# A change to a kernel

A Trainium2 kernel in raw Bass. Each change is traced through the code before it is run; then its result is given, and at the end why.

## The inputs

The reference program's inputs, by name, type and shape:

~~~text
x: float32 [8, 100, 2048]
ctx_4096: float32 [8, 722, 2048]
g_xattn: float32 [1]
g_ffn: float32 [1]
L0_ffn_qweight: int32 [2048, 1536]
L0_ffn_weight_scale: float32 [2048, 1]
L0_ffn_weight_zero_point: float32 [2048, 1]
L0_ffn_bias: float32 [2048]
~~~

## The kernel

This version passes the check below. Parts that the changes do not touch are left out, as marked.

~~~python
from contextlib import ExitStack
import concourse.bass as bass
from concourse import mybir
F32 = mybir.dt.float32
F32R = mybir.dt.float32r
F16 = mybir.dt.float16
I32 = mybir.dt.int32
U16 = mybir.dt.uint16
ALU = mybir.AluOpType
ACT = mybir.ActivationFunctionType
AX = mybir.AxisListType
EPS = 1e-5
X_SCALE = 256.0
BIAS16 = 1024 + 32
def flamingo_block(nc, x, ctx_in, g_xattn, g_ffn, qweight, wscale, wzero, wbias, out):
    B, R, D = x.shape
    K = ctx_in.shape[1]
    N, WP = qweight.shape
    P = 128
    CH = D // P
    GW = K // 2
    assert K % 2 == 0 and GW <= 512 and R <= P
    ROWS = [P, P, GW - 2 * P] * 2
    FIRST = [0, P, 2 * P, GW, GW + P, GW + 2 * P]
    NT = len(ROWS)
    NCH = D // 512
    G4 = D // 4
    LAST = B - 1
    RING = 5
    HALVED = 5
    PAIRS = 3
    ORDER = [0, 1, 2, 5, 3, 4]
    LAST_ORDER = [0, 1, 5, 3, 2, 4]
    AHEAD = 3
    MW = GW + GW % 2
    NB = N // 512
    MT = -(-B * R // P)
    MROWS = [min(P, B * R - m * P) for m in range(MT)]
    RT = 4
    EARLY = (LAST * R) // P
    TAIL = MROWS[-1]
    STRIPS = P // 32
    assert TAIL <= 32 and CH % STRIPS == 0 and EARLY == MT - 2
    with ExitStack() as stack:
        def sb(name, shape, dt=F32):
            return stack.enter_context(nc.sbuf_tensor(name, shape, dt))
        def psum(name, shape):
            return stack.enter_context(nc.psum_tensor(name, shape, F32))
        def sem(name):
            return stack.enter_context(nc.semaphore(name))
        x1_dram = nc.dram_tensor("x1_scratch", (B, R, D), F32, kind="Internal").ap()
        rows_dram = nc.dram_tensor("rows_scratch", (B * R, D), F32, kind="Internal").ap()
        rs_dram = nc.dram_tensor("rs_scratch", (B * R, 1), F32, kind="Internal").ap()
        x1_rows = x1_dram.rearrange("b r d -> (b r) d")
        out_rows = out.rearrange("b r n -> (b r) n")
# ... lines 56 to 60 left out
        xa = sb("xa", [P, D])
        xres = [sb(f"xres{k}", [P, D]) for k in range(2)]
        E = sb("E", [P, 2, GW])
# ... lines 64 to 69 left out
        mr = sb("mr", [P, 2, 2])
        ln = sb("ln", [P, 2, 4])
        half = sb("half", [P, 1])
        soft = sb("soft", [P, 2, 4])
        shift = sb("shift", [P, 2])
        rsum = sb("rsum", [P, 2])
        rneg = sb("rneg", [P, 2])
        rs_all = sb("rs_all", [P, MT])
        gates = sb("gates", [P, 2])
        tg = sb("tg", [P, 3])
        with ExitStack() as attention:
            vhi, vlo = (attention.enter_context(nc.sbuf_tensor(name, [P, PAIRS, D], F32R)) for name in ("vhi", "vlo"))
        late = sb("late", [P, 2 * PAIRS, D])
        def region(par, t, n=1):
            return raw[:, par, t:t + n, :].rearrange("p t d -> p (t d)")
        wraw = [region(0, 2 * k)[:, 0:WP].bitcast(I32) for k in range(2)]
        unp = [region(0, 1)[:, k * 1024:(k + 1) * 1024].bitcast(U16).rearrange("p (j g) -> p j g", j=4) for k in range(2)]
        WT = [region(0, 4, 2).bitcast(F16).rearrange("p (c n) -> p c n", c=CH),
              region(1, 3, 2).bitcast(F16).rearrange("p (c n) -> p c n", c=CH)]
        wn = [xa[:, k * 1024:(k + 1) * 1024].bitcast(F16) for k in range(2)]
        parts = E[:, :, :].rearrange("p g k -> p (g k)")[:, 0:512]
        scB, bB, cB = (late[:, k, :] for k in range(3))
        xrow = [xa[:, :], region(1, 2)]
        XROW = [(0, 0), (0, 1), (1, 0), (0, 2), (1, 1), (0, 3), (1, 2)]
        xT = [b.bitcast(F16).rearrange("p (h c r) -> p h c r", h=2, c=CH)
              for b in (region(0, 3), region(1, 0), region(1, 1), late[:, 4, :], region(1, 5), xres[LAST % 2][:, :])] + [xT_tail]
        x1t = [late[:, 3, k * 512:(k + 1) * 512] for k in range(4)]
        ot = [late[:, 5, k * 512:(k + 1) * 512] for k in range(4)]
        S = psum("S", [P, 2, 512])
        pv = [psum(f"pv{n}", [P, 512]) for n in range(NCH)]
        T = [psum(f"T{k}", [P, 512]) for k in range(2)] + pv[0:2]
        ACC = [S[:, 0, :], S[:, 1, :]] + [b[:, :] for b in pv]
        NA = len(ACC)
# ... lines 103 to 116 left out
        s_out = [sem(f"s_out{k}") for k in range(4)]
# ... lines 118 to 122 left out
        s_free = [sem(f"s_free{k}") for k in range(4)]
        s_pad = sem("s_pad")
        s_qhi = sem("s_qhi")
        s_khi = sem("s_khi")
        s_scores = sem("s_scores")
        s_nmax = sem("s_nmax")
        s_exp = sem("s_exp")
        s_rcp = sem("s_rcp")
        s_coef = sem("s_coef")
        s_pvt = sem("s_pvt")
        s_pv = sem("s_pv")
        s_x1 = sem("s_x1")
        s_stat = [sem(f"s_stat{k}") for k in range(2)]
        s_aggr = [sem(f"s_aggr{k}") for k in range(2)]
        s_var = sem("s_var")
        s_pow = sem("s_pow")
        s_nt = sem("s_nt")
        s_rstd = [sem(f"s_rstd{k}") for k in range(2)]
        s_q = sem("s_q")
        s_shift = sem("s_shift")
# ... lines 143 to 156 left out
        s_parts = sem("s_parts")
        s_wn = sem("s_wn")
        s_wt = [sem(f"s_wt{k}") for k in range(RT)]
        s_y = sem("s_y")
        s_acc = sem("s_acc")
        s_e1 = sem("s_e1")
        s_e2 = sem("s_e2")
        s_mul = sem("s_mul")
        s_o = sem("s_o")
        FILL = {}
        fills = [0] * len(T)
        def fill(kind, i, n, first=0):
            for f in range(first, first + n):
                k = f % 4 if kind == "S" or kind == "q" and i < 2 else f % 2
                FILL[kind, i, f] = k, fills[k]
                fills[k] += 1
# ... lines 173 to 198 left out
        def bank(kind, i, f):
            return FILL[kind, i, f]
        def w_tiles_after(nb, m):
            if m == 4 and nb + 2 < NB:
                return [(nb + 2) * RT]
            if m < RT - 1 and 1 <= nb < NB - 1:
                return [(nb + 1) * RT + m + 1]
            return []
        def batches_for(m):
            return -(-min(B * R, (m + 1) * P) // R)
        def halved(b):
            return HALVED if b < LAST else PAIRS
        def lo_made(eng, b, t):
            eng.wait_ge(s_vlo, b * HALVED + t + 1)
        def x1_stored(eng, n):
            for k in range(2):
                eng.wait_ge(s_x1out[k], 16 * len(range(k, n, 2)))
        block = stack.enter_context(nc.Block())
        @block.sync
        def _(sp):
            def load_ctx(b, t):
                sp.dma_start(raw[0:ROWS[t], b % 2, t, :], ctx_in[b, FIRST[t]:FIRST[t] + ROWS[t], :]).then_inc(s_raw[b % 2][t], 16)
            def used(b, t):
                if t < halved(b):
                    lo_made(sp, b, t)
                    if b == 0:
                        sp.wait_ge(s_scores, 1)
                else:
                    sp.wait_ge(s_pvt, b + 1)
            def next_x(b):
                k, u = bank("q", b - 1, 3)
                sp.wait_ge(s_turned[k], u + 1)
                sp.dma_start(xa[0:R, :], x[b]).then_inc(s_xa, 16)
            def next_xres(i):
                if i >= 2:
                    sp.wait_ge(s_rowsout, 16 * (i - 1))
                sp.dma_start(xres[i % 2][0:R, :], x[i]).then_inc(s_xres[i % 2], 16)
            def x1_out(i):
                sp.wait_ge(s_x1, i * NCH + NCH)
                sp.dma_start(x1_dram[i], xres[i % 2][0:R, :]).then_inc(s_x1out[i % 2], 16)
            def rows_out(i):
                sp.wait_ge(s_rows, i + 1)
                src = xres[i % 2 if i < LAST else 1 - i % 2]
                sp.dma_start(rows_dram[i * R:(i + 1) * R, :], src[0:R, :]).then_inc(s_rowsout, 16)
            def piece(c):
                return slice(c * 512, (c + 1) * 512)
            for c in range(NCH):
                sp.dma_start(xa[0:R, piece(c)], x[0, :, piece(c)]).then_inc(s_xa0[c], 16)
            for g in range(2):
                for c in range(NCH):
# ... lines 249 to 272 left out
            def load_w(n):
                if n >= 2:
                    sp.wait_ge(s_u, n - 1)
                sp.dma_start(wraw[n % 2], qweight[n * P:(n + 1) * P, :]).then_inc(s_w[n % 2], 16)
            def load_rows(m):
                if m == 0:
                    k, u = bank("q", LAST, 3)
                    sp.wait_ge(s_turned[k], u + 1)
                elif XROW[m][1]:
                    k, u = bank("x", XROW.index((XROW[m][0], XROW[m][1] - 1)), 3)
                    sp.wait_ge(s_turned[k], u + 1)
                sp.wait_ge(s_rowsout, 16 * batches_for(m))
                k, u = XROW[m]
                sp.dma_start(xrow[k][0:MROWS[m], :], rows_dram[m * P:m * P + MROWS[m], :]).then_inc(s_xrow[k], 16)
            def load_x1(j):
                nb, m = divmod(j, MT)
                r = MROWS[m]
                if nb == 0 and m == EARLY:
                    x1_stored(sp, B)
                if j >= 4:
                    sp.wait_ge(s_o, j - 3)
                sp.dma_start(x1t[j % 4][0:r, :], x1_rows[m * P:m * P + r, nb * 512:(nb + 1) * 512]).then_inc(s_x1t[j % 4], 16)
            load_rows(0)
            x1_out(LAST - 2)
# ... lines 297 to 313 left out
            load_w(RT + 1)
            sp.wait_ge(s_pv, B * NCH)
            sp.dma_start(scB, wscale.rearrange("n o -> (n o)").partition_broadcast(P)).then_inc(s_scB, 16)
            sp.dma_start(bB, wbias.partition_broadcast(P)).then_inc(s_bB, 16)
            sp.dma_start(cB, wzero.rearrange("n o -> (n o)").partition_broadcast(P)).then_inc(s_cB, 16)
            load_rows(4)
            sp.wait_ge(s_rsout, 16 * LAST)
            sp.dma_start(rs_all[:, 0:EARLY], rs_dram[0:EARLY * P, :].rearrange("(m p) o -> p (m o)", p=P),
                         allow_slow_non_contiguous=True).then_inc(s_rsin[0], 16)
            x1_stored(sp, LAST)
            for j in range(4):
# ... lines 325 to 329 left out
            load_rows(5)
            load_rows(6)
            sp.wait_ge(s_rsout, 16 * B)
            for k in range(EARLY, MT):
                sp.dma_start(rs_all[0:MROWS[k], k:k + 1], rs_dram[k * P:k * P + MROWS[k], :],
                             allow_slow_non_contiguous=True).then_inc(s_rsin[1], 16)
            for nb in range(NB):
                for m in range(MT):
                    j = nb * MT + m
                    r = MROWS[m]
                    sp.wait_ge(s_o, j + 1)
                    sp.dma_start(out_rows[m * P:m * P + r, nb * 512:(nb + 1) * 512], ot[j % 4][0:r, :]).then_inc(s_out[j % 4], 16)
                    if j + 4 < NB * MT:
                        load_x1(j + 4)
                    if nb == 0 and m in (1, 3):
                        load_w(2 * RT + m // 2)
                    for n in w_tiles_after(nb, m):
                        if n + 2 < NB * RT:
                            load_w(n + 2)
            for k in range(4):
                sp.wait_ge(s_out[k], 16 * len(range(k, NB * MT, 4)))
        @block.gpsimd
        def _(pool):
            pool.memset(ident[:, :], 0.0).then_inc(s_id0, 1)
            pool.memset(ident16[:, :], 0.0).then_inc(s_id0, 1)
            pool.memset(half[:, :], -0.5).then_inc(s_half, 1)
            pool.wait_ge(s_id0, 2)
# ... lines 357 to 365 left out
            done = [0]
            def rstd(k, b):
                q = done[0]
                done[0] += 1
                vt, y0, a, c = (ln[0:R, k, i:i + 1] for i in range(4))
                to = X_SCALE if k else 1.0
                pool.wait_ge(s_aggr[k], b + 1)
                pool.tensor_scalar(vt, mr[0:R, k, 1:2], EPS, None, ALU.add).then_inc(s_var, 1)
                pool.wait_ge(s_var, q + 1)
                pool.tensor_tensor(y0, vt, half[0:R, :], ALU.pow).then_inc(s_pow, 1)
                pool.wait_ge(s_pow, q + 1)
                pool.tensor_tensor(a, y0, y0, ALU.mult).then_inc(s_nt, 1)
                pool.wait_ge(s_nt, q * 4 + 1)
                pool.tensor_tensor(a, a, vt, ALU.mult).then_inc(s_nt, 1)
                pool.wait_ge(s_nt, q * 4 + 2)
                pool.tensor_scalar(c, a, -0.5 * to, 1.5 * to, ALU.mult, ALU.add).then_inc(s_nt, 1)
                pool.wait_ge(s_nt, q * 4 + 3)
                pool.tensor_tensor(mr[0:R, k, 1:2], y0, c, ALU.mult).then_inc(s_nt, 1)
                pool.wait_ge(s_nt, q * 4 + 4)
                pool.tensor_tensor(a, mr[0:R, k, 0:1], mr[0:R, k, 1:2], ALU.mult).then_inc(s_shift, 1)
                pool.wait_ge(s_shift, q + 1)
                pool.tensor_scalar(shift[0:R, k:k + 1], a, -1.0, None, ALU.mult).then_inc(s_rstd[k], 1)
            def context_lo(b, t):
                r = ROWS[t]
                pool.wait_ge(s_vhi, b * HALVED + t + 1)
                k = (b * HALVED + t) % PAIRS
                pool.tensor_tensor(vlo[0:r, k, :], raw[0:r, b % 2, t, :], vhi[0:r, k, :].bitcast(F32),
                                   ALU.subtract).then_inc(s_vlo, 1)
            def rs_out(i):
                pool.wait_ge(s_rows, i + 1)
                if i >= 2:
                    pool.wait_ge(s_rsout, 16 * (i - 1))
                pool.tensor_scalar(rneg[0:R, i % 2:i % 2 + 1], rsum[0:R, i % 2:i % 2 + 1], -1.0, None, ALU.mult).then_inc(s_rs, 1)
                pool.wait_ge(s_rs, i + 1)
                if i >= 1:
                    pool.wait_ge(s_rsout, 16 * i)
                pool.dma_start(rs_dram[i * R:(i + 1) * R, :], rneg[0:R, i % 2:i % 2 + 1]).then_inc(s_rsout, 16)
            rstd(0, 0)
            rstd(0, 1)
            pool.wait_ge(s_q, NCH + 1)
            for t in range(PAIRS):
                context_lo(0, t)
# ... lines 408 to 424 left out
        def _(act):
            def copied(kind, i, f, dst, src, **how):
                k, u = bank(kind, i, f)
                act.wait_ge(s_turned[k], u + 1)
                act.activation(dst, src(T[k]), ACT.Copy, **how).then_inc(s_free[k], 1)
            def queries(b, fills=range(4)):
                for f in fills:
                    k, u = bank("q", b, f)
                    act.wait_ge(s_turned[k], u + 1)
                    act.activation(qT[:, 0, 4 * f:4 * f + 4, :], T[k][:, 0:4 * R].rearrange("p (c r) -> p c r", r=R),
                                   ACT.Copy).then_inc(s_qhi, 1)
            def keys_hi(b, between):
                for f in range(2 * CH):
                    if f in between:
                        between[f]()
                    k, u = bank("S", b, f)
                    act.wait_ge(s_turned[k], u + 1)
                    act.activation(khi[:, (b * 2 * CH + f) % RING, 0:GW], T[k][:, 0:GW], ACT.Copy).then_inc(s_khi, 1)
            def context_hi(b, t):
                n = b * HALVED + t
                if n >= PAIRS:
                    was, tile = divmod(n - PAIRS, HALVED)
                    if tile == ORDER[-1]:
                        act.wait_ge(s_pv, was * NCH + NCH)
                    else:
                        act.wait_ge(s_vused, was * (HALVED - 1) + tile + 1)
                act.activation(vhi[0:ROWS[t], n % PAIRS, :], raw[0:ROWS[t], b % 2, t, :], ACT.Copy).then_inc(s_vhi, 1)
            def ln1_norm(b):
                act.wait_ge(s_rstd[0], b + 1)
                act.activation(xa[0:R, :], xa[0:R, :], ACT.Identity, bias=shift[0:R, 0:1], scale=mr[0:R, 0, 1:2]).then_inc(s_q, 1)
            def ln2_norm(b):
                act.wait_ge(s_rstd[1], b + 1)
                if b < LAST:
                    act.wait_ge(s_x1out[b % 2], 16 * (b // 2) + 16)
                else:
                    act.wait_ge(s_rowsout, 16 * LAST)
                if b >= 2:
                    act.wait_ge(s_rs, b - 1)
                dst = xres[b % 2 if b < LAST else 1 - b % 2]
                act.activation(dst[0:R, :], xres[b % 2][0:R, :], ACT.Identity, bias=shift[0:R, 1:2], scale=mr[0:R, 1, 1:2],
                               accum_out=rsum[0:R, b % 2:b % 2 + 1]).then_inc(s_rows, 1)
            def exps(b):
                if b >= 1:
                    k, u = bank("P", b - 1, 1)
                    act.wait_ge(s_turned[k], u + 1)
                act.wait_ge(s_nmax, b + 1)
                act.activation(E[0:R, :, :], S[0:R, :, 0:GW], ACT.Exp, bias=soft[0:R, b % 2, 0:1],
                               accum_out=soft[0:R, b % 2, 1:2]).then_inc(s_exp, 1)
            def probs(b):
                k, u = bank("P", b, 0)
                act.wait_ge(s_turned[k], u + 1)
                act.activation(ph[:, 0, 0:2, :], T[k][:, 0:2 * R].rearrange("p (t r) -> p t r", r=R), ACT.Copy)
                act.activation(ph[0:ROWS[2], 0, 2, :], T[k][0:ROWS[2], 2 * R:3 * R], ACT.Copy).then_inc(s_phi, 1)
                k, u = bank("P", b, 1)
                act.wait_ge(s_turned[k], u + 1)
                if b >= 1:
                    act.wait_ge(s_pv, b * NCH)
                src = T[k][:, 0:2 * R].rearrange("p (t r) -> p t r", r=R)
                if b < LAST:
                    act.activation(pT[0:ROWS[5], :], T[k][0:ROWS[5], 2 * R:3 * R], ACT.Copy)
                    act.activation(ph[:, 0, 3:5, :], src, ACT.Copy).then_inc(s_phi, 1)
                else:
                    act.activation(E[:, :, 0:R], src, ACT.Copy).then_inc(s_phi, 1)
            def rows_hi(m, half):
                if m == 5:
                    x1_stored(act, B)
                r = MROWS[m]
                for f in (2 * half, 2 * half + 1):
                    k, u = bank("x", m, f)
                    act.wait_ge(s_turned[k], u + 1)
                    act.activation(xT[m][:, 0, 4 * f:4 * f + 4, :], T[k][:, :].rearrange("p (c r) -> p c r", r=r),
                                   ACT.Copy).then_inc(s_hi, 1)
            def tail_hi():
                k, u = bank("x", MT - 1, 0)
                act.wait_ge(s_turned[k], u + 1)
                act.activation(xT[MT - 1][:, 0, :, :], T[k][:, :].rearrange("p (c r) -> p c r", r=TAIL), ACT.Copy).then_inc(s_hi, 1)
            def weights(n):
                nb, rt = divmod(n, RT)
                for f in range(2):
                    copied("W", n, f, WT[nb % 2][:, 8 * f:8 * f + 8, rt * P:(rt + 1) * P],
                           lambda t: t[:, :].bitcast(F16).rearrange("p (c n) -> p c n", n=P), bias=-float(BIAS16))
            def weights_exact(n):
                if n >= 2 * RT + 2:
                    act.wait_ge(s_wt[(n - 2) % RT], 16 * ((n - 2) // RT - 1))
                act.wait_ge(s_u, n + 1)
                act.activation(wn[n % 2], unp[n % 2].rearrange("p j g -> p (j g)").bitcast(F16), ACT.Copy,
                               bias=-float(BIAS16)).then_inc(s_wn, 1)
            def weights_turned(n):
                nb, rt = divmod(n, RT)
                act.wait_ge(s_y, (nb - 1) * MT)
                act.wait_ge(s_wn, n - 2 * RT + 1)
                act.dma_start_transpose(WT[nb % 2][:, :, rt * P:(rt + 1) * P], wn[n % 2]).then_inc(s_wt[rt], 16)
            def strips(nb):
                if nb >= 1:
                    act.wait_ge(s_y, nb * MT)
                act.wait_ge(s_strips, nb + 1)
                act.activation(parts, ACC[(nb * MT + MT - 1) % NA][:, :], ACT.Copy).then_inc(s_parts, 1)
            queries(0)
            keys_hi(0, {17: lambda: context_hi(0, 0), 22: lambda: context_hi(0, 1), 27: lambda: context_hi(0, 2)})
            queries(1)
            act.dma_start(xa[0:R, :], x[2]).then_inc(s_xa, 16)
            exps(0)
            act.wait_ge(s_gate, 32)
# ... lines 528 to 585 left out
        @block.vector
        def _(dve):
            def stats_piece(k, b, src, c):
                dve.bn_stats(stats[0:R, k, c, :], src[0:R, c * 512:(c + 1) * 512]).then_inc(s_stat[k], 1)
            def mean_and_variance(k, b):
                dve.wait_ge(s_stat[k], b * NCH + NCH)
                if b >= 1:
                    dve.wait_ge(s_rows if k else s_q, b if k else NCH + b - 1)
                dve.bn_aggr(mr[0:R, k, :], stats[0:R, k, :, :].rearrange("p a b -> p (a b)")).then_inc(s_aggr[k], 1)
            def ln1_stats(b, c):
                if b == 0:
                    dve.wait_ge(s_xa0[c], 16)
                elif c == 0:
                    dve.wait_ge(s_xa, 16 * b)
                stats_piece(0, b, xa, c)
                if c == NCH - 1:
                    mean_and_variance(0, b)
            def ln1_norm(b):
                dve.wait_ge(s_rstd[0], b + 1)
                for p in [xa[0:R, c * 512:(c + 1) * 512] for c in range(NCH)] if b == 0 else [xa[0:R, :]]:
                    dve.tensor_scalar(p, p, mr[0:R, 0, 0:1], mr[0:R, 0, 1:2], ALU.subtract, ALU.mult).then_inc(s_q, 1)
            def row_max(b):
                dve.wait_ge(s_scores, b + 1)
                dve.tensor_reduce(soft[0:R, b % 2, 0:1], S[0:R, :, 0:GW], AX.XY, ALU.max, negate=True).then_inc(s_nmax, 1)
            def coef(b):
                dve.wait_ge(s_exp, b + 1)
                dve.reciprocal(soft[0:R, b % 2, 2:3], soft[0:R, b % 2, 1:2]).then_inc(s_rcp, 1)
                if b == 0:
                    dve.wait_ge(s_tanh, 1)
                dve.wait_ge(s_rcp, b + 1)
                dve.tensor_scalar(soft[0:R, b % 2, 3:4], soft[0:R, b % 2, 2:3], tg[0:R, 0:1], None, ALU.mult).then_inc(s_coef, 1)
            def residual(i):
                dve.wait_ge(s_xres[i % 2], 16 * (i // 2) + 16)
                dve.wait_ge(s_coef, i + 1)
                for n in range(NCH):
                    dve.wait_ge(s_pv, i * NCH + n + 1)
                    piece = xres[i % 2][0:R, n * 512:(n + 1) * 512]
                    dve.scalar_tensor_tensor(out=piece, in0=pv[n][0:R, :], scalar=soft[0:R, i % 2, 3:4], in1=piece,
                                             op0=ALU.mult, op1=ALU.add).then_inc(s_x1, 1)
            def ln2_stats(i):
                dve.wait_ge(s_x1, i * NCH + NCH)
                for c in range(NCH):
                    stats_piece(1, i, xres[i % 2], c)
                mean_and_variance(1, i)
            def probs_lo(b):
# ... lines 631 to 634 left out
                dve.tensor_tensor(ph[0:ROWS[2], 1, 2, :], T[k][0:ROWS[2], 2 * R:3 * R], ph[0:ROWS[2], 0, 2, :].bitcast(F32),
                                  ALU.subtract).then_inc(s_free[k], 1)
                k, u = bank("P", b, 1)
                dve.wait_ge(s_phi, 2 * b + 2)
# ... lines 639 to 641 left out
                dve.tensor_tensor(ph[:, 1, 3:5, :], T[k][:, 0:2 * R].rearrange("p (t r) -> p t r", r=R),
                                  ph[:, 0, 3:5, :].bitcast(F32), ALU.subtract).then_inc(s_free[k], 1)
            def rows_lo(m, half):
                r = MROWS[m]
                for f in (2 * half, 2 * half + 1):
                    k, u = bank("x", m, f)
                    dve.wait_ge(s_hi, 4 * m + f + 1)
                    hi, lo = (xT[m][:, h, 4 * f:4 * f + 4, :] for h in range(2))
                    dve.tensor_tensor(lo, T[k][:, :].rearrange("p (c r) -> p c r", r=r), hi, ALU.subtract).then_inc(s_free[k], 1)
            def tail_lo():
                k, u = bank("x", MT - 1, 0)
                dve.wait_ge(s_hi, 4 * (MT - 1) + 1)
                hi, lo = (xT[MT - 1][:, h, :, :] for h in range(2))
                dve.tensor_tensor(lo, T[k][:, :].rearrange("p (c r) -> p c r", r=TAIL), hi, ALU.subtract).then_inc(s_free[k], 1)
            def unpack_piece(n, k):
                p = wraw[n % 2].bitcast(U16).rearrange("p (g w h) -> p g w h", w=3, h=2)
# ... lines 658 to 675 left out
            def unpack(n):
                for k in range(5):
                    unpack_piece(n, k)
            def scale_and_bias():
                dve.wait_ge(s_scB, 16)
                dve.tensor_scalar(scB, scB, tg[:, 2:3], None, ALU.mult).then_inc(s_k, 1)
                dve.wait_ge(s_bB, 16)
                dve.tensor_scalar(bB, bB, tg[:, 1:2], None, ALU.mult).then_inc(s_consts, 1)
            def shares():
                dve.wait_ge(s_cB, 16)
                dve.wait_ge(s_k, 1)
                dve.scalar_tensor_tensor(out=cB, in0=cB, scalar=32.0, in1=scB, op0=ALU.subtract, op1=ALU.mult).then_inc(s_consts, 1)
            def before(j):
                nb, m = divmod(j, MT)
                r, cols, t = MROWS[m], slice(nb * 512, (nb + 1) * 512), x1t[j % 4]
                if j == 0:
                    dve.wait_ge(s_consts, 2)
                    dve.wait_ge(s_rsin[0], 16)
                if nb == 0 and m == EARLY:
                    dve.wait_ge(s_rsin[1], 16 * (MT - EARLY))
                dve.wait_ge(s_x1t[j % 4], 16 * (j // 4) + 16)
                dve.scalar_tensor_tensor(out=t[0:r, :], in0=cB[0:r, cols], scalar=rs_all[0:r, m:m + 1], in1=t[0:r, :],
                                         op0=ALU.mult, op1=ALU.add).then_inc(s_e1, 1)
                dve.wait_ge(s_e1, j + 1)
                dve.tensor_tensor(t[0:r, :], t[0:r, :], bB[0:r, cols], ALU.add).then_inc(s_e2, 1)
            def after(j):
                nb, m = divmod(j, MT)
                r, cols, o = MROWS[m], slice(nb * 512, (nb + 1) * 512), ot[j % 4]
                if j >= 4:
                    dve.wait_ge(s_out[j % 4], 16 * (j // 4))
                dve.wait_ge(s_y, j + 1)
                dve.tensor_tensor(o[0:r, :], ACC[j % NA][0:r, :], scB[0:r, cols], ALU.mult).then_inc(s_mul, 1)
                dve.wait_ge(s_mul, j + 1)
                dve.wait_ge(s_e2, j + 1)
                dve.tensor_tensor(o[0:r, :], o[0:r, :], x1t[j % 4][0:r, :], ALU.add).then_inc(s_o, 1)
            def queries_lo(b, fills=range(4)):
                for f in fills:
                    k, u = bank("q", b, f)
                    dve.wait_ge(s_qhi, 4 * b + f + 1)
                    dve.tensor_tensor(qT[:, 1, 4 * f:4 * f + 4, :], T[k][:, 0:4 * R].rearrange("p (c r) -> p c r", r=R),
                                      qT[:, 0, 4 * f:4 * f + 4, :].bitcast(F32), ALU.subtract).then_inc(s_free[k], 1)
            def keys_lo(b, between):
                for f in range(2 * CH):
                    if f in between:
                        between[f]()
                    k, u = bank("S", b, f)
                    slot = (b * 2 * CH + f) % RING
                    dve.wait_ge(s_khi, b * 2 * CH + f + 1)
                    dve.tensor_tensor(klo[:, slot, 0:GW], T[k][:, 0:GW], khi[:, slot, 0:GW].bitcast(F32),
                                      ALU.subtract).then_inc(s_free[k], 1)
            dve.memset(khi[:, :, GW:MW].bitcast(F32), 0.0).then_inc(s_pad, 1)
            dve.memset(klo[:, :, GW:MW].bitcast(F32), 0.0).then_inc(s_pad, 1)
            def pieces_of(b, first, step):
                return {first + step * c: lambda c=c: ln1_stats(b, c) for c in range(NCH)}
            def first_coef():
                coef(0)
                dve.tensor_scalar(tg[:, 2:3], tg[:, 1:2], 1.0 / X_SCALE, None, ALU.mult).then_inc(s_tg, 1)
                dve.wait_ge(s_tg, 1)
            for c in range(NCH):
                ln1_stats(0, c)
            ln1_norm(0)
            queries_lo(0)
            keys_lo(0, pieces_of(1, 21, 2))
            ln1_norm(1)
            queries_lo(1)
            row_max(0)
            for i in range(LAST):
# ... lines 743 to 805 left out
        def _(pe):
            def turn(kind, i, f, blocks):
                k, u = bank(kind, i, f)
                if u >= 1:
                    pe.wait_ge(s_free[k], u)
                for dst, src, n in blocks:
                    last = pe.transpose(dst(T[k]), src, ident[0:n, 0:n])
                last.then_inc(s_turned[k], 1)
            def written(kind, i, f):
                k, u = bank(kind, i, f)
                pe.wait_ge(s_free[k], u + 1)
            def at(j, width, r=P):
                return lambda t: t[0:r, j * width:(j + 1) * width]
            def queries(b, fills=range(4)):
                for f in fills:
                    if b == 0:
                        pe.wait_ge(s_q, f + 1)
                    elif f == 0:
                        pe.wait_ge(s_q, b + NCH)
                    turn("q", b, f, [(at(j, R), xa[0:R, (4 * f + j) * P:(4 * f + j + 1) * P], R) for j in range(4)])
            def scores(b, between={}):
                for f in range(2 * CH + AHEAD):
                    if f in between:
                        between[f]()
                    if f < 2 * CH:
# ... lines 831 to 836 left out
                        if b >= 2 and f in (2, 3):
                            pe.wait_ge(s_x1, (b - 2) * NCH + f - 1)
                        turn("S", b, f, [(lambda s, t=t: s[:, t * P:t * P + ROWS[t]],
                                          raw[0:ROWS[t], b % 2, 3 * g + t, c * P:(c + 1) * P], ROWS[t]) for t in range(3)])
                    if f >= AHEAD:
# ... lines 842 to 844 left out
                        if e == 0:
                            if b >= 1:
                                pe.wait_ge(s_exp, b)
                            for d in range(2, 4):
                                written("q", b, d)
                        pe.wait_ge(s_khi, b * 2 * CH + e + 1)
                        for h in range(2):
                            pe.matmul(S[0:R, g, 0:MW], qT[:, h, c, :], khi[:, slot, :], start=(c == 0 and h == 0), stop=False)
                        written("S", b, e)
                        last = pe.matmul(S[0:R, g, 0:MW], qT[:, 0, c, :], klo[:, slot, :], start=False, stop=(c == CH - 1))
                last.then_inc(s_scores, 1)
            def probs(b):
                pe.wait_ge(s_exp, b + 1)
                for f in range(2):
                    turn("P", b, f, [(at(t, R, ROWS[t]), E[0:R, f, t * P:t * P + ROWS[t]], R) for t in range(3)])
            def attend(b, between={}):
                seen = set()
                for o, t in enumerate(ORDER if b < LAST else LAST_ORDER):
# ... lines 863 to 871 left out
                    if t < halved(b):
                        lo_made(pe, b, t)
                        k = (b * HALVED + t) % PAIRS
                        for a, (p, v) in enumerate(((0, vhi), (0, vlo), (1, vhi))):
                            if p == 1:
                                written("P", b, f)
                            for n in range(NCH):
                                if first and a == 0 and b >= 1:
                                    pe.wait_ge(s_x1, (b - 1) * NCH + n + 1)
                                last = pe.matmul(pv[n][0:R, :], ph[0:r, p, t, :], v[0:r, k, n * 512:(n + 1) * 512],
                                                 start=(first and a == 0), stop=(final and a == 2))
                                if final and a == 2:
                                    last.then_inc(s_pv, 1)
                        if not final:
                            last.then_inc(s_vused, 1)
                    else:
                        if t == 5:
                            written("P", b, f)
                        p = pT[0:r, :] if t == 5 else E[0:r, t - 3, 0:R]
                        for n in range(NCH):
                            last = pe.matmul(pv[n][0:R, :], p, raw[0:r, b % 2, t, n * 512:(n + 1) * 512],
                                             start=False, stop=final)
                            if final:
                                last.then_inc(s_pv, 1)
                        if t == 5:
                            last.then_inc(s_pvt, 1)
            def normed(m, fills):
                r = MROWS[m]
                if 0 in fills:
                    pe.wait_ge(s_xrow[XROW[m][0]], 16 * XROW[m][1] + 16)
                for f in fills:
                    n = 512 // r
                    turn("x", m, f, [(at(j, r), xrow[XROW[m][0]][0:r, 4 * gb * P + q:4 * (gb + 1) * P:4], r)
                                     for j in range(n) for q, gb in [divmod(n * f + j, G4 // P)]])
            def weights(n):
                pe.wait_ge(s_u, n + 1)
                for f in range(2):
                    k, u = bank("W", n, f)
                    pe.wait_ge(s_free[k], u)
                    for c in range(8 * f, 8 * f + 8):
                        q, gb = divmod(c, G4 // P)
                        last = pe.transpose(T[k][:, :].bitcast(F16)[:, (c % 8) * P:(c % 8 + 1) * P],
                                            unp[n % 2][:, q, gb * P:(gb + 1) * P].bitcast(F16), ident16[:, :])
                    last.then_inc(s_turned[k], 1)
            def multiply(nb, m, between={}):
                j = nb * MT + m
                r = MROWS[m]
                if m == 0:
                    for f in range(2):
                        if nb < 2:
                            written("W", nb * RT + RT - 1, f)
                    if nb >= 2:
                        for k in range(RT):
                            pe.wait_ge(s_wt[k], 16 * (nb - 1))
                if nb == 0:
                    for f in (2, 3):
                        written("x", m, f)
                if j < 2:
                    pe.wait_ge(s_exp, B)
                elif j < NA:
                    pe.wait_ge(s_x1, LAST * NCH + j - 1)
                else:
                    pe.wait_ge(s_mul, j - NA + 1)
                for c in range(CH):
                    if c in between:
                        between[c]()
                    for h in range(2):
                        last = pe.matmul(ACC[j % NA][0:r, :], xT[m][:, h, c, :], WT[nb % 2][:, c, :],
                                         start=(c == 0 and h == 0), stop=(c == CH - 1 and h == 1))
                last.then_inc(s_y, 1)
            def multiply_tail(nb):
                j = nb * MT + MT - 1
                if nb == 0:
                    written("x", MT - 1, 0)
                pe.wait_ge(s_mul, j - NA + 1)
                for c in range(0, CH, STRIPS):
                    for h in range(2):
                        for k in range(STRIPS):
                            last = pe.matmul(ACC[j % NA][32 * k:32 * k + TAIL, :], xT[MT - 1][:, h, c + k, :],
                                             WT[nb % 2][:, c + k, :], start=(c == 0 and h == 0),
                                             stop=(c == CH - STRIPS and h == 1), tile_position=(0, 32 * k))
                last.then_inc(s_strips, 1)
            def add_strips(nb):
                j = nb * MT + MT - 1
                pe.wait_ge(s_parts, nb + 1)
                pe.matmul(ACC[j % NA][0:TAIL, :], fold[:, 0:TAIL], parts, start=True, stop=True).then_inc(s_y, 1)
            pe.wait_ge(s_id, 2)
            pe.wait_ge(s_fold, 1 + STRIPS)
            pe.wait_ge(s_pad, 2)
            queries(0)
# ... lines 962 to 974 left out
            multiply(0, 3, {8: lambda: weights(RT + 2)})
            multiply(0, 4, {3: lambda: normed(5, (0, 1)), 8: lambda: normed(5, (2, 3)), 13: lambda: normed(6, (0,))})
            multiply_tail(0)
            multiply(0, 5, {8: lambda: weights(RT + 3)})
            add_strips(0)
            for nb in range(1, NB):
                for m in range(MT):
                    if m == MT - 2:
                        multiply_tail(nb)
                    if m < MT - 1:
                        multiply(nb, m)
                    else:
                        add_strips(nb)
_INS = ["x", "ctx_4096", "g_xattn", "g_ffn", "L0_ffn_qweight", "L0_ffn_weight_scale", "L0_ffn_weight_zero_point", "L0_ffn_bias"]
def kernel(**inputs):
    import numpy as np
    import concourse.bacc as bacc
    from concourse.bass_utils import run_bass_kernel_spmd
    nc = bacc.Bacc("TRN2", target_bir_lowering=False, num_devices=1)
    arrays, args = {}, []
    for name in _INS:
        a = np.ascontiguousarray(inputs[name])
        arrays[f"in_{name}"] = a
        args.append(nc.dram_tensor(f"in_{name}", a.shape, mybir.dt.from_np(a.dtype), kind="ExternalInput").ap())
    shape = np.asarray(inputs["x"]).shape
    args.append(nc.dram_tensor("out_y", shape, F32, kind="ExternalOutput").ap())
    flamingo_block(nc, *args)
    r = run_bass_kernel_spmd(nc, [arrays], core_ids=[0])
    return r.results[0]["out_y"]
~~~

## The check

Each version is built for the chip and then run in the instruction-level simulator with its race detector on. The run must end, and the outputs must be finite and agree with the reference within bounds. A version can fail by a data race, a semaphore race, a deadlock, NaN or inf, wrong values, a read of memory that it has not written, or a refusal by the build. The simulator fills memory that was never written with NaN and refuses most reads of bytes that still belong to an earlier tile. The race detector takes semaphore waits and drains, with what follows from them, as order. Queue order serves between TensorE's matmuls and transposes, except in the row-tile case below; on another engine it does not order a compute instruction's write after an earlier compute instruction's read, whatever the distance. It also counts as data races, when nothing orders them, two engines on one PSUM bank and 32-partition quadrant, reads included; two matmuls from different row tiles of one tiling mode into one bank and quadrant; and two Pool instructions in which different Q7 cores both read or both write the same 16 partitions, the cores being counted from each operand's start partition. A wait on an engine's compute instruction covers its earlier compute instructions. Most reads of SBUF or PSUM bytes last written under another tensor's name are refused, padding included.

## Change 1, to the kernel above

~~~diff
--- before.py
+++ after.py
@@ -76,6 +76,7 @@
         rneg = sb("rneg", [P, 2])
         rs_all = sb("rs_all", [P, MT])
         gates = sb("gates", [P, 2])
+        scale0 = sb("scale0", [P, 1])
         tg = sb("tg", [P, 3])
         with ExitStack() as attention:
             vhi, vlo = (attention.enter_context(nc.sbuf_tensor(name, [P, PAIRS, D], F32R)) for name in ("vhi", "vlo"))
@@ -126,6 +127,7 @@
         s_khi = sem("s_khi")
         s_scores = sem("s_scores")
         s_nmax = sem("s_nmax")
+        s_max0 = sem("s_max0")
         s_exp = sem("s_exp")
         s_rcp = sem("s_rcp")
         s_coef = sem("s_coef")
@@ -163,6 +165,7 @@
         s_e2 = sem("s_e2")
         s_mul = sem("s_mul")
         s_o = sem("s_o")
+        s_last = sem("s_last")
         FILL = {}
         fills = [0] * len(T)
         def fill(kind, i, n, first=0):
@@ -204,6 +207,9 @@
             if m < RT - 1 and 1 <= nb < NB - 1:
                 return [(nb + 1) * RT + m + 1]
             return []
+        def tile(j):
+            nb, p = divmod(j, MT)
+            return nb, p if nb < NB - 1 or p < MT - 2 else 2 * MT - 3 - p
         def batches_for(m):
             return -(-min(B * R, (m + 1) * P) // R)
         def halved(b):
@@ -285,7 +291,7 @@
                 k, u = XROW[m]
                 sp.dma_start(xrow[k][0:MROWS[m], :], rows_dram[m * P:m * P + MROWS[m], :]).then_inc(s_xrow[k], 16)
             def load_x1(j):
-                nb, m = divmod(j, MT)
+                nb, m = tile(j)
                 r = MROWS[m]
                 if nb == 0 and m == EARLY:
                     x1_stored(sp, B)
@@ -333,9 +339,8 @@
             for k in range(EARLY, MT):
                 sp.dma_start(rs_all[0:MROWS[k], k:k + 1], rs_dram[k * P:k * P + MROWS[k], :],
                              allow_slow_non_contiguous=True).then_inc(s_rsin[1], 16)
-            for nb in range(NB):
-                for m in range(MT):
-                    j = nb * MT + m
+            for j in range(NB * MT - 1):
+                    nb, m = tile(j)
                     r = MROWS[m]
                     sp.wait_ge(s_o, j + 1)
                     sp.dma_start(out_rows[m * P:m * P + r, nb * 512:(nb + 1) * 512], ot[j % 4][0:r, :]).then_inc(s_out[j % 4], 16)
@@ -346,8 +351,15 @@
                     for n in w_tiles_after(nb, m):
                         if n + 2 < NB * RT:
                             load_w(n + 2)
+            j = NB * MT - 1
+            nb, m = tile(j)
+            for h in range(2):
+                sp.wait_ge(s_o, j + 1 + h)
+                sp.dma_start(out_rows[m * P:m * P + MROWS[m], nb * 512 + 256 * h:nb * 512 + 256 * h + 256],
+                             ot[j % 4][0:MROWS[m], 256 * h:256 * h + 256]).then_inc(s_last, 16)
             for k in range(4):
-                sp.wait_ge(s_out[k], 16 * len(range(k, NB * MT, 4)))
+                sp.wait_ge(s_out[k], 16 * len(range(k, NB * MT - 1, 4)))
+            sp.wait_ge(s_last, 32)
         @block.gpsimd
         def _(pool):
             pool.memset(ident[:, :], 0.0).then_inc(s_id0, 1)
@@ -369,6 +381,7 @@
                 done[0] += 1
                 vt, y0, a, c = (ln[0:R, k, i:i + 1] for i in range(4))
                 to = X_SCALE if k else 1.0
+                dst = mr[0:R, k, 1:2] if (k, b) != (0, 0) else scale0[0:R, :]
                 pool.wait_ge(s_aggr[k], b + 1)
                 pool.tensor_scalar(vt, mr[0:R, k, 1:2], EPS, None, ALU.add).then_inc(s_var, 1)
                 pool.wait_ge(s_var, q + 1)
@@ -380,9 +393,9 @@
                 pool.wait_ge(s_nt, q * 4 + 2)
                 pool.tensor_scalar(c, a, -0.5 * to, 1.5 * to, ALU.mult, ALU.add).then_inc(s_nt, 1)
                 pool.wait_ge(s_nt, q * 4 + 3)
-                pool.tensor_tensor(mr[0:R, k, 1:2], y0, c, ALU.mult).then_inc(s_nt, 1)
+                pool.tensor_tensor(dst, y0, c, ALU.mult).then_inc(s_nt, 1)
                 pool.wait_ge(s_nt, q * 4 + 4)
-                pool.tensor_tensor(a, mr[0:R, k, 0:1], mr[0:R, k, 1:2], ALU.mult).then_inc(s_shift, 1)
+                pool.tensor_tensor(a, mr[0:R, k, 0:1], dst, ALU.mult).then_inc(s_shift, 1)
                 pool.wait_ge(s_shift, q + 1)
                 pool.tensor_scalar(shift[0:R, k:k + 1], a, -1.0, None, ALU.mult).then_inc(s_rstd[k], 1)
             def context_lo(b, t):
@@ -469,7 +482,7 @@
                     act.wait_ge(s_turned[k], u + 1)
                 act.wait_ge(s_nmax, b + 1)
                 act.activation(E[0:R, :, :], S[0:R, :, 0:GW], ACT.Exp, bias=soft[0:R, b % 2, 0:1],
-                               accum_out=soft[0:R, b % 2, 1:2]).then_inc(s_exp, 1)
+                               scale=1.0 if b else scale0[0:R, :], accum_out=soft[0:R, b % 2, 1:2]).then_inc(s_exp, 1)
             def probs(b):
                 k, u = bank("P", b, 0)
                 act.wait_ge(s_turned[k], u + 1)
@@ -518,7 +531,8 @@
                 if nb >= 1:
                     act.wait_ge(s_y, nb * MT)
                 act.wait_ge(s_strips, nb + 1)
-                act.activation(parts, ACC[(nb * MT + MT - 1) % NA][:, :], ACT.Copy).then_inc(s_parts, 1)
+                j = nb * MT + MT - 1 - (nb == NB - 1)
+                act.activation(parts, ACC[j % NA][:, :], ACT.Copy).then_inc(s_parts, 1)
             queries(0)
             keys_hi(0, {17: lambda: context_hi(0, 0), 22: lambda: context_hi(0, 1), 27: lambda: context_hi(0, 2)})
             queries(1)
@@ -589,6 +603,8 @@
                 dve.bn_stats(stats[0:R, k, c, :], src[0:R, c * 512:(c + 1) * 512]).then_inc(s_stat[k], 1)
             def mean_and_variance(k, b):
                 dve.wait_ge(s_stat[k], b * NCH + NCH)
+                if (k, b) == (0, 1):
+                    dve.wait_ge(s_rstd[0], 1)
                 if b >= 1:
                     dve.wait_ge(s_rows if k else s_q, b if k else NCH + b - 1)
                 dve.bn_aggr(mr[0:R, k, :], stats[0:R, k, :, :].rearrange("p a b -> p (a b)")).then_inc(s_aggr[k], 1)
@@ -600,13 +616,21 @@
                 stats_piece(0, b, xa, c)
                 if c == NCH - 1:
                     mean_and_variance(0, b)
+            def centred():
+                dve.wait_ge(s_aggr[0], 1)
+                for p in [xa[0:R, c * 512:(c + 1) * 512] for c in range(NCH)]:
+                    dve.tensor_scalar(p, p, mr[0:R, 0, 0:1], None, ALU.subtract).then_inc(s_q, 1)
             def ln1_norm(b):
                 dve.wait_ge(s_rstd[0], b + 1)
-                for p in [xa[0:R, c * 512:(c + 1) * 512] for c in range(NCH)] if b == 0 else [xa[0:R, :]]:
-                    dve.tensor_scalar(p, p, mr[0:R, 0, 0:1], mr[0:R, 0, 1:2], ALU.subtract, ALU.mult).then_inc(s_q, 1)
+                dve.tensor_scalar(xa[0:R, :], xa[0:R, :], mr[0:R, 0, 0:1], mr[0:R, 0, 1:2], ALU.subtract, ALU.mult).then_inc(s_q, 1)
             def row_max(b):
                 dve.wait_ge(s_scores, b + 1)
-                dve.tensor_reduce(soft[0:R, b % 2, 0:1], S[0:R, :, 0:GW], AX.XY, ALU.max, negate=True).then_inc(s_nmax, 1)
+                nmax = soft[0:R, b % 2, 0:1]
+                dve.tensor_reduce(nmax, S[0:R, :, 0:GW], AX.XY, ALU.max, negate=True).then_inc(s_nmax if b else s_max0, 1)
+                if b == 0:
+                    dve.wait_ge(s_max0, 1)
+                    dve.wait_ge(s_rstd[0], 1)
+                    dve.tensor_scalar(nmax, nmax, scale0[0:R, :], None, ALU.mult).then_inc(s_nmax, 1)
             def coef(b):
                 dve.wait_ge(s_exp, b + 1)
                 dve.reciprocal(soft[0:R, b % 2, 2:3], soft[0:R, b % 2, 1:2]).then_inc(s_rcp, 1)
@@ -686,7 +710,7 @@
                 dve.wait_ge(s_k, 1)
                 dve.scalar_tensor_tensor(out=cB, in0=cB, scalar=32.0, in1=scB, op0=ALU.subtract, op1=ALU.mult).then_inc(s_consts, 1)
             def before(j):
-                nb, m = divmod(j, MT)
+                nb, m = tile(j)
                 r, cols, t = MROWS[m], slice(nb * 512, (nb + 1) * 512), x1t[j % 4]
                 if j == 0:
                     dve.wait_ge(s_consts, 2)
@@ -699,15 +723,19 @@
                 dve.wait_ge(s_e1, j + 1)
                 dve.tensor_tensor(t[0:r, :], t[0:r, :], bB[0:r, cols], ALU.add).then_inc(s_e2, 1)
             def after(j):
-                nb, m = divmod(j, MT)
-                r, cols, o = MROWS[m], slice(nb * 512, (nb + 1) * 512), ot[j % 4]
+                nb, m = tile(j)
+                r, o = MROWS[m], ot[j % 4]
                 if j >= 4:
                     dve.wait_ge(s_out[j % 4], 16 * (j // 4))
-                dve.wait_ge(s_y, j + 1)
-                dve.tensor_tensor(o[0:r, :], ACC[j % NA][0:r, :], scB[0:r, cols], ALU.mult).then_inc(s_mul, 1)
-                dve.wait_ge(s_mul, j + 1)
-                dve.wait_ge(s_e2, j + 1)
-                dve.tensor_tensor(o[0:r, :], o[0:r, :], x1t[j % 4][0:r, :], ALU.add).then_inc(s_o, 1)
+                halves = 2 if j == NB * MT - 1 else 1
+                w = 512 // halves
+                for h in range(halves):
+                    part, cols = slice(h * w, (h + 1) * w), slice(nb * 512 + h * w, nb * 512 + (h + 1) * w)
+                    dve.wait_ge(s_y, j + 1 + h)
+                    dve.tensor_tensor(o[0:r, part], ACC[j % NA][0:r, part], scB[0:r, cols], ALU.mult).then_inc(s_mul, 1)
+                    dve.wait_ge(s_mul, j + 1 + h)
+                    dve.wait_ge(s_e2, j + 1)
+                    dve.tensor_tensor(o[0:r, part], o[0:r, part], x1t[j % 4][0:r, part], ALU.add).then_inc(s_o, 1)
             def queries_lo(b, fills=range(4)):
                 for f in fills:
                     k, u = bank("q", b, f)
@@ -733,7 +761,7 @@
                 dve.wait_ge(s_tg, 1)
             for c in range(NCH):
                 ln1_stats(0, c)
-            ln1_norm(0)
+            centred()
             queries_lo(0)
             keys_lo(0, pieces_of(1, 21, 2))
             ln1_norm(1)
@@ -914,7 +942,7 @@
                                             unp[n % 2][:, q, gb * P:(gb + 1) * P].bitcast(F16), ident16[:, :])
                     last.then_inc(s_turned[k], 1)
             def multiply(nb, m, between={}):
-                j = nb * MT + m
+                j = nb * MT + m + (nb == NB - 1 and m == MT - 2)
                 r = MROWS[m]
                 if m == 0:
                     for f in range(2):
@@ -932,15 +960,18 @@
                     pe.wait_ge(s_x1, LAST * NCH + j - 1)
                 else:
                     pe.wait_ge(s_mul, j - NA + 1)
-                for c in range(CH):
-                    if c in between:
-                        between[c]()
-                    for h in range(2):
-                        last = pe.matmul(ACC[j % NA][0:r, :], xT[m][:, h, c, :], WT[nb % 2][:, c, :],
-                                         start=(c == 0 and h == 0), stop=(c == CH - 1 and h == 1))
-                last.then_inc(s_y, 1)
+                pieces = 2 if j == NB * MT - 1 else 1
+                w = 512 // pieces
+                for cols in (slice(k * w, (k + 1) * w) for k in range(pieces)):
+                    for c in range(CH):
+                        if c in between:
+                            between[c]()
+                        for h in range(2):
+                            last = pe.matmul(ACC[j % NA][0:r, cols], xT[m][:, h, c, :], WT[nb % 2][:, c, cols],
+                                             start=(c == 0 and h == 0), stop=(c == CH - 1 and h == 1))
+                    last.then_inc(s_y, 1)
             def multiply_tail(nb):
-                j = nb * MT + MT - 1
+                j = nb * MT + MT - 1 - (nb == NB - 1)
                 if nb == 0:
                     written("x", MT - 1, 0)
                 pe.wait_ge(s_mul, j - NA + 1)
@@ -952,7 +983,7 @@
                                              stop=(c == CH - STRIPS and h == 1), tile_position=(0, 32 * k))
                 last.then_inc(s_strips, 1)
             def add_strips(nb):
-                j = nb * MT + MT - 1
+                j = nb * MT + MT - 1 - (nb == NB - 1)
                 pe.wait_ge(s_parts, nb + 1)
                 pe.matmul(ACC[j % NA][0:TAIL, :], fold[:, 0:TAIL], parts, start=True, stop=True).then_inc(s_y, 1)
             pe.wait_ge(s_id, 2)
@@ -978,13 +1009,14 @@
             multiply(0, 5, {8: lambda: weights(RT + 3)})
             add_strips(0)
             for nb in range(1, NB):
-                for m in range(MT):
-                    if m == MT - 2:
+                for m in range(MT - 1):
+                    if m == MT - 2 - (nb == NB - 1):
                         multiply_tail(nb)
-                    if m < MT - 1:
-                        multiply(nb, m)
-                    else:
+                    if m == MT - 2 and nb == NB - 1:
                         add_strips(nb)
+                    multiply(nb, m)
+                if nb < NB - 1:
+                    add_strips(nb)
 _INS = ["x", "ctx_4096", "g_xattn", "g_ffn", "L0_ffn_qweight", "L0_ffn_weight_scale", "L0_ffn_weight_zero_point", "L0_ffn_bias"]
 def kernel(**inputs):
     import numpy as np
~~~

### Trace

1. The diff in order:
 - New SBUF `scale0` [P,1]; new semaphores `s_max0` and `s_last`.
 - `tile(j)` swaps the last two tiles of the last column block; `load_x1`, `before`, `after` and the SP output loop use it.
 - SP writes the last tile out in two column halves, on `s_last`; the final `s_out` counts stop at j = NB*MT-2.
 - Pool `rstd(0,0)` writes `scale0` instead of `mr[0:R,0,1:2]`.
 - ACT `exps(0)` takes `scale0` as its scale; `strips` picks another bank in the last block.
 - DVE: `mean_and_variance(0,1)` gains a wait, `centred` replaces `ln1_norm(0)`, `row_max(0)` multiplies by `scale0`, and `after` splits the last tile.
 - PE: `multiply`, `multiply_tail` and `add_strips` are renumbered for the last block, the last `multiply` is split into two column pieces, and the order of calls changes.

2. Sizes. `weights` fills 8 chunks in each of two fills, so CH = 16, D = 2048 and NCH = 4. N = 2048 matches the output shape, so NB = 4. `XROW` has six entries before the tail's and the tail turns CH blocks into one 512-wide bank, giving MT = 7 and TAIL = 32. NA = 2 + 4 = 6, and NB*MT = 28. `scale0` adds four bytes per partition before padding; the total cannot be formed from the printed lines.

3. Does `centred` touch `xa` or `mr` unordered? It waits `s_aggr[0] >= 1`, which covers the four `bn_stats` reads of `xa` and the write of the mean. Its four increments bring `s_q` to 4, as PE's `pe.wait_ge(s_q, f + 1)` needs. `ln1_norm(1)` then makes it 5, matching Pool's `NCH + 1` and PE's `b + NCH`. The counts hold.

4. `bn_aggr` for (0,1) overwrites `mr[0:R,0,:]`, which Pool reads in `rstd(0,0)`: the variance for `vt`, and the mean for `a`. The added `dve.wait_ge(s_rstd[0], 1)` comes after Pool's last instruction of that call. `s_q >= 4` covers the reads in `centred`. Pool's first `rstd` needs only `s_aggr[0] >= 1` and its own chain, so the new wait adds no cycle.

5. Who writes `scale0` before it is read? Pool writes rows 0:R, waits `s_nt >= 4`, reads it, then increments `s_shift` and `s_rstd[0]`. DVE reads it after `s_rstd[0] >= 1`. ACT reads it after `s_nmax >= 1`, whose increment for b = 0 comes from the DVE multiply behind that wait. Both operands are fp32 [R,1], and ACT may take a per-partition scale. Written and ordered before both reads.

6. Values for b = 0: S holds the centred query times the keys, per query row. `exp(scale0*S + nmax)` with `nmax = -max(S)*scale0` equals the earlier softmax, since `scale0` is positive. The in-place multiply of `nmax` waits `s_max0 >= 1`, so the same-engine read-after-write is ordered. `s_nmax` still rises once per batch.

7. `tile(j)` in the last block, nb = 3: p = 0..4 unchanged, p = 5 gives m = 6, p = 6 gives m = 5. So j = 26 is the 32-row tail, and j = 27 is the full tile of 128 rows. `load_x1(27)` waits `s_o >= 24`, so x1t slot 3 is free of j = 23. `w_tiles_after(3, m)` returns nothing for any m, so the swap moves no weight load.

8. Output counts. SP's loop covers j = 0..26, waiting `s_o >= j + 1`. `s_out[3]` gets six DMAs (j = 3..23), and `after(27)` waits 16*6. The final waits are for 7, 7, 7 and 6 DMAs. The last halves wait `s_o >= 28` and `>= 29`, and `s_last` is waited only at its full 32, so no intermediate DMA count matters.

9. PE order in the last block. At m = 4, `multiply_tail(3)` comes first, with j = 26 and bank ACC[2], waiting `s_mul >= 21`, past j = 20, the bank's last user. Then `multiply(3,4)`: j = 25, ACC[1], `s_mul >= 20`. Then `add_strips(3)`: j = 26, ACC[2]. Then `multiply(3,5)`: j = 27, ACC[3], `s_mul >= 22`. `s_y` becomes 26, 27, 28, 29 for j = 25, j = 26 and the two pieces of 27. `after` asks for 26, 27, 28 and 29. None depends on a later PE instruction.

10. ACT `strips(3)` waits `s_y >= 21`, which covers `add_strips(2)`'s read of `parts`, and `s_strips >= 4`. It copies ACC[26 % 6] = ACC[2], the bank the tail wrote. `add_strips(3)` waits `s_parts >= 4` before writing that bank. The renumbering agrees. A middle trip, nb = 1, keeps tail j = 13 and `multiply(1,5)` j = 12.

11. Can DVE read half 0 of ACC[3] while PE writes half 1? ACC[3] is `pv[1]`, [P,512] fp32: 2 KiB per partition, one whole bank. The last `multiply` has `pieces = 2`, w = 256. The first piece writes columns 0:256 over rows 0:128, ending in `last.then_inc(s_y, 1)`, which makes `s_y` 28. PE then issues 32 matmuls into `ACC[3][0:128, 256:512]` without any wait between the pieces.

12. On the other side `after(27)`, h = 0, executes `dve.wait_ge(s_y, j + 1 + h)`, that is 28, then `dve.tensor_tensor(o[0:r, part], ACC[j % NA][0:r, part], ...)`, reading columns 0:256 of the same bank on all four quadrants. The wait orders it after piece 0 only. Piece 1 waits on nothing from DVE: its only `s_mul` wait is the 22 before both pieces. The columns are disjoint, but the Trainium skill's page "PSUM — Partial Sum Buffer" says collisions go by bank and 32-partition quadrant, whatever the address, and that a reader against a TensorE write at disjoint columns raises the error. The pair has no order in either direction.

13. Does another wait close it indirectly? `s_mul >= 28` is waited only by DVE itself, the `s_o` waits are on SP, and PE executes nothing after piece 1. Nothing closes the pair. Piece 1's `start=True` clears written-bits only, so piece 0's finished data stays; the values are not the first fault.

14. Parts of DVE's calling loop, `attend` and `scores` are not printed, but step 11's pair needs only printed bodies. The LayerNorm change, the tile swap and the output counts close. The forecast rests on the last output tile: PE writing the second half of one PSUM bank while VectorE reads the first half, unordered on every schedule. The race detector should report that as a PSUM bank conflict.

Verdict before the run: it fails with a data race (chance of passing: 4 in 100).

### Result

The version failed with a data race.

~~~text
PsumBankConflict: PSUM bank conflict (core 0): DVE READ(pv1) and the earlier PE WRITE(pv1) both use PSUM bank 3, partitions 0-31, and nothing orders them: the earlier instruction is PE instruction #3368 and engine DVE is only synchronized with PE instructions through #3348.
Prior Instruction I-7617 :  PE Matmult out=[dt.float32@pv1_set+256:[[512, 128], [1, 256]]] in=[dt.float16@raw_set+41728:[[49152, 128], [1, 256]], dt.float16@xres1_set+3200:[[4096, 128], [1, 128]]] start_tensor_calc=False stop_tensor_calc=False tile_size=(128, 128) tile_position=(0, 0) 
Current Instruction I-3079 : DVE TensorTensor wait:S[s_y]>=28 out=[dt.float32@late_set+11776:[[12288, 128], [1, 256]]] in=[dt.float32@pv1_set:[[512, 128], [1, 256]], dt.float32@late_set+1536:[[12288, 128], [1, 256]]] op=AluOpType.mult  update:S[s_mul]++1
~~~

## Trying a fix

Steps 11 and 12 found it. `pv1` is `ACC[3]`. PE #3348 ends piece 0; #3368 is piece 1's twentieth matmul (c = 9, h = 1). DVE waits `S[s_y]>=28`, so #3368 stays unordered. Piece 1 needs its own bank, free of earlier readers.

~~~diff
--- before.py
+++ after.py
@@ -733,5 +733,5 @@
                     part, cols = slice(h * w, (h + 1) * w), slice(nb * 512 + h * w, nb * 512 + (h + 1) * w)
                     dve.wait_ge(s_y, j + 1 + h)
-                    dve.tensor_tensor(o[0:r, part], ACC[j % NA][0:r, part], scB[0:r, cols], ALU.mult).then_inc(s_mul, 1)
+                    dve.tensor_tensor(o[0:r, part], ACC[(j + h) % NA][0:r, part], scB[0:r, cols], ALU.mult).then_inc(s_mul, 1)
                     dve.wait_ge(s_mul, j + 1 + h)
                     dve.wait_ge(s_e2, j + 1)
@@ -963,10 +963,13 @@
                 pieces = 2 if j == NB * MT - 1 else 1
                 w = 512 // pieces
-                for cols in (slice(k * w, (k + 1) * w) for k in range(pieces)):
+                for n in range(pieces):
+                    cols = slice(n * w, (n + 1) * w)
+                    if n:
+                        pe.wait_ge(s_mul, j + n - NA + 1)
                     for c in range(CH):
                         if c in between:
                             between[c]()
                         for h in range(2):
-                            last = pe.matmul(ACC[j % NA][0:r, cols], xT[m][:, h, c, :], WT[nb % 2][:, c, cols],
+                            last = pe.matmul(ACC[(j + n) % NA][0:r, cols], xT[m][:, h, c, :], WT[nb % 2][:, c, cols],
                                              start=(c == 0 and h == 0), stop=(c == CH - 1 and h == 1))
                     last.then_inc(s_y, 1)
~~~

Piece 1 moves to `ACC[4]`, that is `pv[2]`, last read by DVE for j = 22. The new wait `s_mul >= 23` orders that read first and depends on no later PE work, so no deadlock arises. DVE's half 0 stays on `ACC[3]`, and half 1 reads `ACC[4]` after `s_y >= 29`. No count or space total changes. What remains is a fault hidden behind the first, perhaps in unprinted lines. Chance of passing: 91 in 100.

The patched version passed the check.

The run confirms that no conflict, race or deadlock is left under the check; the patched version was not run on a chip. The patch cures the fault: piece 1 fills `ACC[4]` while DVE reads `ACC[3]`. It keeps the split, and with it the chance for DVE's first half to overlap PE's second piece. It gives up only a little freedom, since piece 1 now also waits for `s_mul` >= 23, DVE's read for j = 22.

## Why change 1 failed

The rule is that of the PSUM skill page and of the check: two engines conflict by bank and 32-partition quadrant, whatever the columns. Before the change, the 128-row tile m = 5 of the last block was j = 26, and a single `s_y` increment followed all 32 of its matmuls, so DVE's read came after every write of that tile to its bank.

A chip can be harmed too, when the two accesses overlap in time: the skill page measured a TensorE write against a VectorE read as an error on 20 of 20 executes, with readers mostly getting wrong data. This kernel on a chip: not run.

The trace in hindsight. The forecast was right, and steps 11 and 12 decided it. Recounting gives the same figures: `s_mul` waits of 20, 21 and 22 for j = 25, 26 and 27, `s_y` of 26 to 29, and final `s_out` counts of 7, 7, 7 and 6. Step 14 notes the left-out DVE calling loop, but the finding did not rest on it. The patched version keeps `scale0`, the tile swap and the split output and passes, which agrees with steps 3 to 10 as far as the check goes.

To carry over. When a PSUM accumulator is split by columns so that one engine can read the first part while TensorE fills the next, check that the parts lie in different banks or that a wait orders them. Per-piece semaphores and disjoint columns do not separate accesses within one bank and quadrant.
